# A change to a kernel

A Trainium2 kernel in raw Bass. Each change is traced through the code before it is run; then its result is given, and at the end why.

## The inputs

From the reference program:

~~~python
kernel_name = 'mk_gnn_preln_d4_gnn_r32_41ba97'
~~~

The reference program's inputs, by name, type and shape:

~~~text
x: float32 [3125, 128]
src: int32 [103125]
dst: int32 [103125]
edge_attr_64: float32 [103125, 64]
edge_type_100: int32 [103125]
L0_gnn_msg_w1: float32 [192, 128]
L0_gnn_msg_b1: float32 [128]
L0_gnn_msg_w2: float32 [128, 128]
L0_gnn_msg_b2: float32 [128]
L0_gnn_upd_w1: float32 [256, 128]
L0_gnn_upd_b1: float32 [128]
L0_gnn_upd_w2: float32 [128, 128]
L0_gnn_upd_b2: float32 [128]
L1_gnn_W: float32 [128, 128]
L1_gnn_attn: float32 [256]
L1_gnn_rel_emb: float32 [100, 1]
L2_gnn_W: float32 [128, 128]
L2_gnn_b: float32 [128]
L3_gnn_W_self: float32 [128, 128]
L3_gnn_b_self: float32 [128]
L3_gnn_W_neigh: float32 [128, 128]
L3_gnn_b_neigh: float32 [128]
~~~

## The kernel

This version passes the check below. Parts that the changes do not touch are left out, as marked.

~~~python
from contextlib import ExitStack
import concourse.bass as bass
from concourse import mybir
F32 = mybir.dt.float32
F16 = mybir.dt.float16
BF16 = mybir.dt.bfloat16
I32 = mybir.dt.int32
ALU = mybir.AluOpType
ACT = mybir.ActivationFunctionType
AX = mybir.AxisListType
ds = bass.ds
P = 128
D = 128
N = 3125
NT = -(-N // P)
# ... lines 16 to 19 left out
EC = -(-E // P)
ER = E - (P - 1) * EC
NREL = 100
BINS = NT * NT
ROW = D + 4
CH = 13
NCH = EC // CH
assert EC % (2 * CH) == 0
G = 4
RING = 4
LOOPS = -(-(EC + BINS + NT * (G - 1)) // (G * RING))
TT = LOOPS * RING * G
TCOL = -(-TT // P)
DUMMY = NT * P * NT
# ... lines 34 to 36 left out
INTERNAL = "Internal"
def back(i, k, n):
    return (i + (k - n) // RING if (k - n) // RING else i), (k - n) % RING
def loads(nc, engine, ap, top):
    return nc.values_load_multi_w_load_instructions(
        ap, engines=[engine], min_val=0, max_val=top,
        skip_runtime_bounds_check_because="the table counts bins: its values are in range by construction")[1]
class Chain:
    def __init__(self, eng, sem):
        self.eng, self.sem, self.count, self.i, self.per = eng, sem, 0, None, 0
# ... lines 47 to 51 left out
        self.i, self.per, self.base = i, per, self.count
# ... lines 53 to 58 left out
def build(nc, x, src, dst, ea, et, w1, b1, w2, b2, u1, c1, u2, c2,
          W1, attn, rel, W2, bb2, Ws, bs, Wn, bn, out):
    sortd = nc.dram_tensor("sorted_rows", [TT * P, ROW], F32, kind=INTERNAL).ap()
    ar = nc.dram_tensor("count_matrices", [(NT + 1) * P * NT, 2 * P], F32, kind=INTERNAL).ap()
# ... lines 63 to 65 left out
    with ExitStack() as top:
        def tsb(name, shape, dt=F32):
            return top.enter_context(nc.sbuf_tensor(name, shape, dt))
        def sem(name):
            return top.enter_context(nc.semaphore(name))
# ... lines 71 to 97 left out
        tilei = msb("tilei", [1, 3, TT], I32)
        keep = msb("keep", [P, TT])
        S = msb("S", [P, NT + 1, D + 1])
# ... lines 101 to 151 left out
        with ExitStack() as ctx:
# ... lines 153 to 155 left out
            s_ld = sem("loads")
            s_ms = sem("memsets")
            s_x = sem("x_padding")
# ... lines 159 to 162 left out
            def _(sp):
                sp.wait_ge(s_x, 1)
# ... lines 165 to 186 left out
            def _(dve):
                nc.vector.memset(X[:], 0.0).then_inc(s_x, 1)
# ... lines 189 to 201 left out
        with ExitStack() as srt:
            def sb(name, shape, dt=F32):
                return srt.enter_context(nc.sbuf_tensor(name, shape, dt))
            raw = sb("raw", [P, 3, EC], I32)
            hi = sb("hi", [P, 2, EC], I32)
            lo = sb("lo", [P, 3, EC])
            tile = sb("tile", [P, 2, EC])
            binf = sb("binf", [P, EC])
            iota25 = sb("iota25", [P, NT])
            iota625 = sb("iota625", [P, BINS], F16)
            tri = sb("tri", [P, P], F16)
            ntri = sb("ntri", [P, P], F16)
            typ = sb("typ", [P, EC])
            relt = sb("relt", [P, NREL])
            iotar = sb("iotar", [P, NREL])
            starts = sb("starts", [1, 2, BINS])
            incb = sb("incb", [P, BINS])
            with ExitStack() as ctx:
                SUB = 62
                ohd = ctx.enter_context(nc.sbuf_tensor("ohd", [P, 2, SUB, NT], F16))
                ohs = ctx.enter_context(nc.sbuf_tensor("ohs", [P, 2, SUB, NT], F16))
# ... lines 223 to 227 left out
                dcol = ctx.enter_context(nc.sbuf_tensor("dcol", [P, 1], I32))
# ... lines 229 to 241 left out
                s_w = sem("h_weights")
                s_pc = sem("h_pool_chain")
                s_rt = sem("h_row_totals")
                s_pre = sem("h_prefix")
# ... lines 246 to 265 left out
                def _(act):
                    act.wait_ge(s_ld, 16 * 7)
                    sv = sortd.rearrange("(n p k) w -> n p (k w)", p=P, k=ZR)
                    with act.Fori(0, TT // ZR) as n:
                        act.dma_start(sv[ds(n, 1)].squeeze(0), zrow[:].rearrange("p k w -> p (k w)")).then_inc(s_zd, 16)
                @block.gpsimd
                def _(pool):
# ... lines 273 to 283 left out
                    nc.gpsimd.iota(dcol[:], pattern=[[0, 1]], base=0, channel_multiplier=1).then_inc(s_con, 1)
# ... lines 285 to 292 left out
                def _(dve):
# ... lines 294 to 300 left out
                    link(nc.vector.tensor_single_scalar(raw[:, 0:2, :], raw[:, 0:2, :], P - 1, ALU.bitwise_and))
# ... lines 302 to 305 left out
                    for n in range(EC // SUB):
# ... lines 307 to 309 left out
                        for k, oh in ((0, ohd), (1, ohs)):
# ... lines 311 to 318 left out
                    link(nc.vector.tensor_copy(cnti[:, 0, :], cnt[:, 2, :]))
                    link(nc.vector.tensor_single_scalar(cnti[:, 1, :], cnti[:, 0, :], 7, ALU.logical_shift_right))
                    link(nc.vector.tensor_copy(cnt[:, 2, :], cnti[:, 1, :]))
                    link(nc.vector.tensor_tensor_scan(cnt[:, 3, :], ones[0:NT, 0:NT], cnt[:, 2, :], 0.0, ALU.mult, ALU.add))
                    link(nc.vector.tensor_scalar(cnt[:, 7, 2:3], cnt[:, 3, NT - 1:NT], float(G - 1), None, ALU.add))
                    link(nc.vector.tensor_copy(cnti[:, 0, 0:1], cnt[:, 7, 2:3]))
                    link(nc.vector.tensor_single_scalar(cnti[:, 1, 0:1], cnti[:, 0, 0:1], -G, ALU.bitwise_and))
                    nc.vector.tensor_copy(cnt[:, 7, 0:1], cnti[:, 1, 0:1]).then_inc(s_rt, 1)
                    dve.wait_ge(s_pre, 1)
                    link(nc.vector.tensor_copy(cnt[:, 7, 1:2], pre[:, 0:1]))
                    link(nc.vector.tensor_scalar(cnt[:, 6, :], cnt[:, 3, :], cnt[:, 7, 1:2], None, ALU.add))
                    link(nc.vector.tensor_tensor(cnt[:, 3, :], cnt[:, 6, :], cnt[:, 2, :], ALU.subtract))
                    link(nc.vector.tensor_scalar(cnt[:, 4, :], cnt[:, 3, :], float(P), None, ALU.mult))
                    link(nc.vector.tensor_tensor(cnt[:, 6, NT - 1:NT], cnt[:, 7, 0:1], cnt[:, 7, 1:2], ALU.add))
                    nc.vector.tensor_tensor(cnt[:, 5, :], cnt[:, 4, :], cnt[:, 0, :], ALU.add).then_inc(s_st, 1)
                    with dve.Fori(0, EC // WC) as i:
                        nc.vector.tensor_copy(tw[:, 0, :], typ[:, ds(i * WC, WC)]).then_inc(s_w, 1)
                        dve.wait_ge(s_w, i * 3 + 1)
                        for c in range(WC):
                            last = nc.vector.scalar_tensor_tensor(jw[:, c, :], iotar[:], tw[:, 0, c:c + 1], relt[:],
                                                                  ALU.is_equal, ALU.mult, accum_out=tw[:, 1, c:c + 1])
                        last.then_inc(s_w, 1)
                        dve.wait_ge(s_w, i * 3 + 2)
                        nc.vector.tensor_copy(lo[:, 2, ds(i * WC, WC)], tw[:, 1, :]).then_inc(s_w, 1)
                        dve.wait_ge(s_w, i * 3 + 3)
                    dve.wait_ge(s_bo, 80)
                    for k in range(3):
                        for j in range(TCOL):
                            link(nc.vector.tensor_scalar(junk[:], incb[:], kidx[:, k, j:j + 1], None, ALU.is_le,
                                                         ALU.add, accum_out=table[:, k, j:j + 1]))
                    link(nc.vector.tensor_tensor(table[:, 0, :], table[:, 0, :], table[:, 1, :], ALU.is_equal))
                    link(nc.vector.tensor_tensor(table[:, 2, :], table[:, 2, :], table[:, 1, :], ALU.is_equal))
                    for j in range(TCOL):
                        link(nc.vector.tensor_scalar(junk[:, 0:NT], edges[:], table[:, 1, j:j + 1], None, ALU.is_le,
                                                     ALU.add, accum_out=table[:, 3, j:j + 1]))
                    link(nc.vector.scalar_tensor_tensor(table[:, 1, :], table[:, 3, :], -float(NT), table[:, 1, :],
                                                        ALU.mult, ALU.add))
                    link(nc.vector.scalar_tensor_tensor(junk[:, 0:TCOL], table[:, 3, :], float(P * NT), table[:, 1, :],
                                                        ALU.mult, ALU.add))
                    link(nc.vector.tensor_single_scalar(dcol[:, 0:1], dcol[:, 0:1], 3, ALU.bitwise_and))
                    link(nc.vector.tensor_scalar(dcolf[:], dcol[:], float(DUMMY), None, ALU.add))
                    link(nc.vector.tensor_scalar(junk[:, TCOL:2 * TCOL], junk[:, 0:TCOL], dcolf[:, 0:1], -1.0,
                                                 ALU.subtract, ALU.mult))
                    link(nc.vector.tensor_tensor(junk[:, TCOL:2 * TCOL], junk[:, TCOL:2 * TCOL], table[:, 2, :], ALU.mult))
                    nc.vector.tensor_tensor(table[:, 2, :], junk[:, 0:TCOL], junk[:, TCOL:2 * TCOL], ALU.add).then_inc(s_tb, 1)
                @block.tensor
                def _(pe):
                    for n in range(EC // SUB):
                        pe.wait_ge(s_oh, n + 1)
                        for c in range(SUB):
                            a = n * SUB + c
                            last = nc.tensor.matmul(hist[:, a % 2, 0:NT], ohs[:, n % 2, c, :], ohd[:, n % 2, c, :],
                                                    start=(a < 2), stop=(a >= EC - 2))
                        last.then_inc(s_mm, 1)
                    pe.wait_ge(s_rt, 1)
                    nc.tensor.matmul(pre[:, 0:1], triF[0:NT, 0:NT], cnt[:, 7, 0:1], start=True, stop=True).then_inc(s_pre, 1)
            with ExitStack() as ctx:
                trow = nc.dram_tensor("tile_rows", [4, TCOL * P], F32, kind=INTERNAL).ap()
                tf = ctx.enter_context(nc.sbuf_tensor("tf", [1, 3, TT], F32))
                tT = ctx.enter_context(nc.sbuf_tensor("tT", [TCOL, 4, P], F32))
                tp = ctx.enter_context(nc.psum_tensor("tb_tp", [TCOL, 4, P], F32))
                s_t = sem("tb_transposed")
                s_c = sem("tb_copied")
                s_b = sem("tb_bounce")
                block = ctx.enter_context(nc.Block())
                @block.tensor
                def _(pe):
                    for k in range(4):
                        last = nc.tensor.transpose(tp[:, k, :], table[:, k, :], ident[:])
                    last.then_inc(s_t, 1)
                @block.vector
                def _(dve):
                    dve.wait_ge(s_t, 1)
                    nc.vector.tensor_copy(tT[:], tp[:]).then_inc(s_c, 1)
                    dve.wait_ge(s_b, 80)
                    nc.vector.tensor_copy(tilei[:], tf[:])
                @block.sync
                def _(sp):
                    sp.wait_ge(s_zd, 16 * (TT // ZR))
# ... lines 398 to 400 left out
                    sp.dma_start(keep[:], trow[0, 0:TT].partition_broadcast(P)).then_inc(s_b, 16)
                    for k, r in ((0, 1), (1, 3), (2, 2)):
                        sp.dma_start(tf[:, k, :], trow[r:r + 1, 0:TT]).then_inc(s_b, 16)
                    sp.wait_ge(s_b, 80)
            with ExitStack() as ctx:
# ... lines 406 to 411 left out
                rows = sb2("rows", [P, 2, CH, ROW])
# ... lines 413 to 417 left out
                run = ctx.enter_context(nc.psum_tensor("run", [P, 2, 2 * BANK], F32))
# ... lines 419 to 442 left out
                def _(sp):
                    sp.wait_ge(s_pad, 2)
                    def load(i, h, first):
# ... lines 446 to 448 left out
                        sp.dma_start(ef[0:P - 1, h, :, :],
                                     ea[0:(P - 1) * EC, :].rearrange("(p c) d -> p c d", c=EC)[:, ds(c0, CH), :]).then_inc(s_row[h], 16)
                    def load_last(i, h, n):
                        c0 = (P - 1) * EC + (i * 2 + h) * CH
                        sp.dma_start(ef[P - 1:P, h, 0:n, :], ea[ds(c0, n), :].unsqueeze(0)).then_inc(s_row[h], 16)
# ... lines 454 to 470 left out
                def _(act):
                    act.wait_ge(s_pad, 2)
                    def projected(i, k):
                        h, c = half(k)
                        act.wait_ge(s_q, i * K + k + 1)
                        nc.scalar.activation(rows[:, h, c, 0:D], pe_q[:, k % 2, 0:D], ACT.Copy).then_inc(s_cq, 1)
                    def step(i, first):
                        for k in range(K):
# ... lines 479 to 483 left out
                            if c == 0:
# ... lines 485 to 487 left out
                                nc.scalar.activation(rows[:, h, :, D:D + 3].rearrange("p c k -> p k c"),
                                                     lo[:, :, ds((i * 2 + h) * CH, CH)], ACT.Copy).then_inc(s_idx, 1)
# ... lines 490 to 496 left out
                def _(dve):
                    nc.vector.memset(rows[:], 0.0).then_inc(s_pad, 1)
                    nc.vector.memset(ef[:], 0.0).then_inc(s_pad, 1)
                    def step(i, first):
                        for h in range(2):
# ... lines 502 to 504 left out
                            nc.vector.tensor_copy(binc[:, h, :], binf[:, ds(c0, CH)]).then_inc(s_bin, 1)
# ... lines 506 to 558 left out
                    with pe.Fori(1, BODIES) as i:
                        step(i, False)
                    project(BODIES - 1, K - 1, False)
                @block.gpsimd
                def _(pool):
                    def step(i):
                        for k in range(K):
                            h, c = half(k)
                            if c == 0:
                                pool.wait_ge(s_idx, i * 2 + h + 1)
                            pool.wait_ge(s_cq, i * K + k + 1)
                            pool.wait_ge(s_int, i * K + k + 1)
                            pool.sem_inc(s_go, 1)
                            pool.indirect_dma_start(
                                sortd, bass.IndirectOffsetOnAxis(ap=posi[:, h, c:c + 1], axis=0),
                                rows[:, h, c, :], None).then_inc(s_sc[h], 16)
                    step(0)
                    with pool.Fori(1, BODIES) as i:
                        step(i)
                    for h in range(2):
                        pool.wait_ge(s_sc[h], 16 * CH * BODIES)
        with ExitStack() as ctx:
            def sb(name, shape, dt=F32):
                return ctx.enter_context(nc.sbuf_tensor(name, shape, dt))
            def pb(name, shape, dt=F32):
                return ctx.enter_context(nc.psum_tensor(name, shape, dt))
            PN = sb("PN", [P, NT + 1, 3, D], BF16)
            pr = sb("pr", [P, 2, 2, D])
            iota16 = sb("iota16", [P, P], BF16)
            ident16 = sb("ident16", [P, P], BF16)
            rt = sb("rt", [P, RING, G, ROW])
            ohd = sb("ohd_e", [P, RING, G, P], BF16)
            ohw = sb("ohw_e", [P, RING, G, P])
            ohs = sb("ohs_e", [P, RING, G, P])
            ohs16 = sb("ohs16_e", [P, RING, G, P], BF16)
            dT = sb("dT", [P, 2, G, P], BF16)
# ... lines 595 to 601 stand in the diff
            ps = pb("ps", [P, 2, BANK])
            s_pn = sem("e_pn")
            s_pc = sem("e_pn_copied")
            s_pr = sem("e_pn_parts")
            s_k = sem("e_constants")
            s_rt = [sem("e_rows%d" % r) for r in range(RING)]
            s_od = sem("e_dst_onehots")
            s_os = sem("e_src_onehots")
            s_o3 = sem("e_last_src_onehot")
            s_o16 = sem("e_src_onehots16")
            s_td = sem("e_dst_turned")
            s_cd = sem("e_dst_copied")
            s_x = sem("e_hidden")
            s_pre = sem("e_pre")
            s_y = sem("e_excess")
            s_g = sem("e_leaky")
            s_ow = sem("e_weighted_onehots")
            s_m = sem("e_pair_products")
# ... lines 620 to 626 stand in the diff
            GROUPS = LOOPS * RING
            @block.sync
            def _(sp):
                def load(n, r):
                    sp.dma_start(rt[:, r, :, :], sv[ds(n, 1)].squeeze(0)).then_inc(s_rt[r], 16)
                def step(i, k, more):
                    n = i * RING + k
                    rows = loads(nc, mybir.EngineType.SP, tilei[0:1, 2, ds(n * G, G)], DUMMY + 3)
                    for j in range(G):
                        if more and j == 2:
                            sp.wait_ge(s_pre, n + 2)
                            sp.wait_ge(s_ow, n + 2)
                            sp.wait_ge(s_os, n + 2)
# ... lines 640 to 646 stand in the diff
                sp.wait_ge(s_ow, 1)
                sp.wait_ge(s_os, 1)
                sp.wait_ge(s_o3, 1)
                load(RING, 0)
                with sp.Fori(0, LOOPS - 2) as i:
                    for k in range(RING):
                        step(i, k, True)
                for k in range(RING):
# ... lines 655 to 662 stand in the diff
                    n = i * RING + k
                    pool.wait_ge(s_rt[k], i * 16 + 16)
                    if not first:
                        pool.wait_ge(s_sp, n - RING + 1)
                        pool.wait_ge(s_o16, n - RING + 1)
                    pool.sem_inc(s_go, 1)
                    for j in range(G - 1):
                        last = nc.gpsimd.tensor_scalar(ohs[:, k, j, :], iota128[:], rt[:, k, j, D + 1:D + 2], None, ALU.is_equal)
                    last.then_inc(s_os, 1)
                def leaky(i, k, first):
                    n = i * RING + k
                    pool.wait_ge(s_y, n + 1)
                    if not (first and k < 2):
                        pool.wait_ge(s_sp, n - 1)
                    pool.sem_inc(s_go, 1)
                    nc.gpsimd.tensor_tensor(hid[:, k % 2, :, 0:D], pre[:, k % 2, :, :], excess[:, k % 2, :, :],
                                            ALU.add).then_inc(s_g, 1)
                onehots(0, 0, True)
                for k in range(RING):
                    onehots(*back(0, k, -1), k + 1 < RING)
                    if k:
                        leaky(0, k - 1, True)
                with pool.Fori(1, LOOPS - 1) as i:
                    for k in range(RING):
                        onehots(*back(i, k, -1), False)
                        leaky(*back(i, k, 1), False)
                for k in range(RING):
                    if k + 1 < RING:
                        onehots(LOOPS - 1, k + 1, False)
                    leaky(*back(LOOPS - 1, k, 1), False)
                leaky(LOOPS - 1, RING - 1, False)
            @block.scalar
            def _(act):
                def negative(i, k, first):
                    n = i * RING + k
                    act.wait_ge(s_pre, n + 1)
                    if not (first and k < 2):
                        act.wait_ge(s_g, n - 1)
                    nc.scalar.activation(excess[:, k % 2, :, :], pre[:, k % 2, :, :], ACT.Relu, scale=-0.8).then_inc(s_y, 1)
                def step(i, k, first):
                    n = i * RING + k
                    if not (first and k < 2):
                        act.wait_ge(s_x, n - 1)
                    act.wait_ge(s_td, n + 1)
                    nc.scalar.activation(dT[:, k % 2, :, :], pdt[:, k % 2, 0:G, :], ACT.Copy).then_inc(s_cd, 1)
                    if not (first and k < 1):
                        negative(*back(i, k, 1), first)
                    if not first:
                        act.wait_ge(s_m, 2 * (n - RING) + 2)
                    act.wait_ge(s_os, n + 1)
                    act.wait_ge(s_o3, n + 1)
                    nc.scalar.activation(ohs16[:, k, :, :], ohs[:, k, :, :], ACT.Copy).then_inc(s_o16, 1)
                    for j in range(G):
                        last = nc.scalar.activation(ohw[:, k, j, :], ohd[:, k, j, :], ACT.Copy, scale=rt[:, k, j, D + 2:D + 3])
                    last.then_inc(s_ow, 1)
                for k in range(RING):
                    step(0, k, True)
                with act.Fori(1, LOOPS) as i:
                    for k in range(RING):
                        step(i, k, False)
                negative(LOOPS - 1, RING - 1, False)
            @block.tensor
            def _(pe):
                for t in range(NT):
                    if t >= 2:
                        pe.wait_ge(s_pc, t - 1)
                    nc.tensor.matmul(px[:, t % 2, 0, :], HT[:, t * P:(t + 1) * P], wl["w1a"][:], start=True, stop=False)
                    nc.tensor.matmul(px[:, t % 2, 0, :], ones[0:1, :], brow["b1"][:], start=False, stop=True).then_inc(s_pn, 1)
                pe.wait_ge(s_k, 1)
                def turn(i, k, first):
                    n = i * RING + k
                    pe.wait_ge(s_od, n + 1)
                    if not (first and k < 2):
                        pe.wait_ge(s_cd, n - 1)
# ... lines 737 to 763 stand in the diff
                    if not (first and k < 2):
                        pe.wait_ge(s_sa, n - 1)
                    for j in range(G):
                        last = nc.tensor.matmul(ps[:, k % 2, 0:D + 1], ohs[:, k, j, :], hid[:, k % 2, j, :],
                                                start=(j == 0), stop=(j == G - 1))
                    last.then_inc(s_sp, 1)
# ... lines 770 to 792 stand in the diff
                nc.vector.tensor_copy(ident16[:], ident[:])
                nc.vector.memset(acc[:], 0.0)
                nc.vector.memset(hid[:], 1.0)
                link = Chain(dve, s_pr)
                for t in range(NT):
                    dve.wait_ge(s_pn, t + 1)
                    v = px[:, t % 2, 0, :]
                    link(nc.vector.tensor_copy(PN[:, t, 0, :], v))
                    link(nc.vector.tensor_tensor(pr[:, t % 2, 0, :], v, PN[:, t, 0, :], ALU.subtract))
                    nc.vector.tensor_copy(PN[:, t, 1, :], pr[:, t % 2, 0, :]).then_inc(s_pc, 1)
                    dve.wait_ge(s_pc, t + 1)
                    nc.vector.tensor_tensor(PN[:, t, 2, :], pr[:, t % 2, 0, :], PN[:, t, 1, :], ALU.subtract)
                link(nc.vector.memset(PN[:, NT, :, :], 0.0))
                dve.drain().then_inc(s_k, 1)
                dve.wait_ge(s_k, 1)
                def onehots(i, k, first, js):
                    n = i * RING + k
                    if js[0] == 0:
                        dve.wait_ge(s_rt[k], i * 16 + 16)
                        if not first:
                            dve.wait_ge(s_m, 2 * (n - RING) + 2)
                    for j in js:
                        last = nc.vector.tensor_scalar(ohd[:, k, j, :], iota16[:], rt[:, k, j, D:D + 1], None, ALU.is_equal)
                    if js[-1] == G - 1:
                        last.then_inc(s_od, 1)
                def add(i, k, first):
                    n = i * RING + k
                    dve.wait_ge(s_x, n + 1)
                    if not (first and k < 2):
                        dve.wait_ge(s_g, n - 1)
                    nc.vector.tensor_tensor(pre[:, k % 2, :, :], px[:, k % 2, :, :], rt[:, k, :, 0:D], ALU.add).then_inc(s_pre, 1)
                def collect(i, k, first, j):
# ... lines 825 to 841 stand in the diff
                    Sv = S[:, ds(st, 1), :].squeeze(1)
                    nc.vector.tensor_tensor(Sv, Sv, ps[:, k % 2, 0:D + 1], ALU.add).then_inc(s_sa, 1)
                def source_onehot(i, k, first):
                    n = i * RING + k
                    dve.wait_ge(s_rt[k], i * 16 + 16)
                    if not first:
                        dve.wait_ge(s_sp, n - RING + 1)
                    nc.vector.tensor_scalar(ohs[:, k, G - 1, :], iota128[:], rt[:, k, G - 1, D + 1:D + 2], None,
                                            ALU.is_equal).then_inc(s_o3, 1)
                def step(i, k, first, final):
# ... lines 852 to 870 stand in the diff
                for k in range(RING):
                    step(0, k, True, False)
                with dve.Fori(1, LOOPS - 1) as i:
                    for k in range(RING):
                        step(i, k, False, False)
# ... lines 876 to 886 stand in the diff
            AG = ctx.enter_context(nc.sbuf_tensor("AG", [P, NP], F32))
            Y2 = ctx.enter_context(nc.sbuf_tensor("Y2", [P, 2, BANK], F32))
            c02 = ctx.enter_context(nc.sbuf_tensor("c02", [P, 1], F32))
            tp = ctx.enter_context(nc.psum_tensor("u_tp", [P, 2, BANK], F32))
            tr = ctx.enter_context(nc.psum_tensor("u_tr", [1, 2, BANK], F32))
            mm = ctx.enter_context(nc.psum_tensor("u_mm", [P, 2, BANK], F32))
            po = ctx.enter_context(nc.psum_tensor("u_po", [P, 2, BANK], F32))
            s_t = sem("u_transposed")
            s_tc = sem("u_transposed_copied")
            s_a = sem("u_aggregate")
            s_ac = sem("u_aggregate_copied")
            s_h = sem("u_hidden")
            s_y = sem("u_hidden_02")
            s_hc = sem("u_hidden_done")
            s_o = sem("u_out")
            s_x = sem("u_x")
            s_c = sem("u_bias_02")
            block = ctx.enter_context(nc.Block())
            NC = len(CUTS)
            @block.tensor
            def _(pe):
                def turn(c):
                    a, b = CUTS[c]
                    if c >= 2:
                        pe.wait_ge(s_tc, c - 1)
                    for t in range(a // P, b // P):
                        o = t * P - a
                        nc.tensor.transpose(tp[:, c % 2, o:o + P], S[:, t, 0:D], ident[:])
                        last = nc.tensor.transpose(tr[:, c % 2, o:o + P], S[:, t, D:D + 1], ident[:])
                    last.then_inc(s_t, 1)
                def aggregate(c):
                    a, b = CUTS[c]
                    pe.wait_ge(s_tc, c + 1)
                    if c >= 1:
                        pe.wait_ge(s_hc, c)
                    nc.tensor.matmul(mm[:, 0, 0:b - a], wl["w2"][:], ST[:, a:b], start=True, stop=False)
                    nc.tensor.matmul(mm[:, 0, 0:b - a], brow["b2"][:], OD[:, a:b], start=False, stop=True).then_inc(s_a, 1)
                def hidden(c):
                    a, b = CUTS[c]
                    nc.tensor.matmul(mm[:, 1, 0:b - a], wl["u1a"][:], HT[:, a:b], start=True, stop=False)
                    pe.wait_ge(s_ac, c + 1)
                    nc.tensor.matmul(mm[:, 1, 0:b - a], wl["u1b"][:], AG[:, a:b], start=False, stop=True).then_inc(s_h, 1)
                def out_tiles(c):
                    a, b = CUTS[c]
                    pe.wait_ge(s_hc, c + 1)
                    for t in range(a // P, b // P):
                        if t >= 2:
                            pe.wait_ge(s_x, t - 1)
# ... lines 935 to 937 left out
                for c in range(NC):
# ... lines 939 to 941 left out
                    hidden(c)
# ... lines 943 to 954 left out
            def _(dve):
# ... lines 956 to 961 left out
                for c, (a, b) in enumerate(CUTS):
# ... lines 963 to 967 left out
                    for t in range(a // P, b // P):
                        dve.wait_ge(s_o, t + 1)
                        nc.vector.tensor_tensor(X[:, t, :], X[:, t, :], po[:, t % 2, 0:D], ALU.add).then_inc(s_x, 1)
        mid.close()
        layernorm(1)
        arv = ar.rearrange("(s p q) c -> s p q c", p=P, q=NT)
        HALF = [(0, 12), (12, NT)]
        with ExitStack() as lay:
# ... lines 976 to 980 left out
            with ExitStack() as ctx:
# ... lines 982 to 997 left out
                def _(sp):
                    with nc.allow_non_contiguous_dma(reason="the attention vector as two columns"):
# ... lines 1000 to 1034 left out
            with ExitStack() as ctx:
# ... lines 1036 to 1045 left out
                def _(sp):
                    def load(s, h):
                        a, b = HALF[h]
                        sp.dma_start(ab[:, a:b, :], arv[ds(s, 1), :, a:b, 0:P].squeeze(0)).then_inc(s_ld[h], 16)
# ... lines 1050 to 1057 left out
                def _(dve):
                    def step(s, first):
                        for h, (a, b) in enumerate(HALF):
# ... lines 1061 to 1063 left out
                            nc.vector.tensor_scalar(tm[:, a:b, :], ab[:, a:b, :], 0.0, ss[:, 2, ds(s, 1)], ALU.is_gt,
# ... lines 1065 to 1082 left out
            with ExitStack() as ctx:
                mc = ctx.enter_context(nc.sbuf_tensor("mc", [P, 3, NT], F32))
                dm = ctx.enter_context(nc.sbuf_tensor("dm", [P, 2 * NT], F32))
                dT = ctx.enter_context(nc.sbuf_tensor("dmT", [2 * NT, P], F32))
# ... lines 1087 to 1092 left out
                s_m = sem("x_rows")
# ... lines 1094 to 1099 left out
                def _(pe):
# ... lines 1101 to 1109 left out
                    pe.wait_ge(s_m, 1)
                    nc.tensor.transpose(pr[:, 0:P], dm[:], ident[:]).then_inc(s_mt, 1)
                @block.vector
                def _(dve):
# ... lines 1114 to 1125 left out
                    nc.vector.scalar_tensor_tensor(dm[:, NT:2 * NT], sd[:], 0.01, mc[:, 2, :], ALU.mult,
                                                   ALU.subtract).then_inc(s_m, 1)
                    dve.wait_ge(s_mt, 1)
                    nc.vector.tensor_copy(dT[:], pr[:, 0:P]).then_inc(s_mc, 1)
                @block.sync
                def _(sp):
                    sp.wait_ge(s_mc, 1)
                    sp.dma_start(nodes_row.rearrange("a (t p) -> (a t) p", p=P), dT[:]).then_inc(s_b, 16)
# ... lines 1134 to 1137 left out
            with ExitStack() as ctx:
# ... lines 1139 to 1153 left out
                s_w = sem("w_stationary")
# ... lines 1155 to 1166 left out
                def _(sp):
                    def load(s, h):
                        a, b = HALF[h]
                        sp.dma_start(arb[:, a:b, :, :].rearrange("p q a d -> p (q a d)"),
                                     arv[ds(s, 1), :, a:b, :].squeeze(0).rearrange("p q c -> p (q c)")).then_inc(s_ld[h], 16)
# ... lines 1172 to 1179 left out
                def _(act):
                    def step(s, first):
                        for h, (a, b) in enumerate(HALF):
# ... lines 1183 to 1186 left out
                            nc.scalar.activation(ex[:, h, 0:b - a, :], RBv[:, 0, a:b, :], ACT.Exp,
                                                 bias=ss[:, 0, ds(s, 1)]).then_inc(s_e, 1)
                            nc.scalar.activation(tmp2[:, a:b, :], RBv[:, 1, a:b, :], ACT.Exp,
                                                 bias=ss[:, 1, ds(s, 1)]).then_inc(s_e, 1)
# ... lines 1191 to 1193 left out
                        nc.scalar.activation(hw[:], H[:, ds(s, 1), :].squeeze(1), ACT.Copy).then_inc(s_w, 1)
# ... lines 1195 to 1229 left out
                def _(pe):
                    def step(s, first, final):
                        pe.wait_ge(s_w, s + 1)
                        seen = -1
                        for h, a, b in PIECES:
# ... lines 1235 to 1238 left out
                            last = nc.tensor.matmul(num[:, c, a - c * BANK:b - c * BANK], hw[:],
                                                    rx[:].rearrange("p q d -> p (q d)")[:, a:b],
                                                    start=first, stop=final, skip_group_check=True)
# ... lines 1242 to 1248 left out
            with ExitStack() as ctx:
# ... lines 1250 to 1255 left out
                s_x = sem("q_x")
                block = ctx.enter_context(nc.Block())
                @block.tensor
                def _(pe):
# ... lines 1260 to 1262 left out
                    for t in range(NT):
                        if t >= 2:
                            pe.wait_ge(s_x, t - 1)
                        nc.tensor.matmul(po[:, t % 2, 0:D], DG[:, t * P:(t + 1) * P], wl["W1"][:], start=True, stop=True).then_inc(s_o, 1)
                @block.vector
                def _(dve):
# ... lines 1269 to 1272 left out
                    for t in range(NT):
                        dve.wait_ge(s_o, t + 1)
                        nc.vector.scalar_tensor_tensor(X[:, t, :], po[:, t % 2, 0:D], rden[:, t:t + 1], X[:, t, :],
                                                       ALU.mult, ALU.add).then_inc(s_x, 1)
        layernorm(2)
        def gather_product(tag, scale, AGT):
            with ExitStack() as ctx:
# ... lines 1280 to 1283 left out
                s_ld = [sem("g_load%d_" % r + tag) for r in range(R)]
                s_w = sem("g_stationary" + tag)
# ... lines 1286 to 1288 left out
                with nc.Block() as block:
                    @block.sync
                    def _(sp):
                        def load(s, r):
                            sp.dma_start(ab[:, r, :, :], arv[ds(s, 1), :, :, 0:P].squeeze(0)).then_inc(s_ld[r], 16)
# ... lines 1294 to 1300 left out
                    def _(act):
                        def step(i, first):
                            for r in range(R):
# ... lines 1304 to 1306 left out
                                src = H[:, ds(i * R + r, 1), :].squeeze(1)
                                nc.scalar.activation(hw[:, r, :], src, ACT.Copy,
                                                     scale=1.0 if scale is None else scale[:, ds(i * R + r, 1)]).then_inc(s_w, 1)
# ... lines 1310 to 1313 left out
                    def _(pe):
                        def step(i, first, final):
                            for r in range(R):
                                pe.wait_ge(s_w, i * R + r + 1)
                                pe.wait_ge(s_ld[r], i * 16 + 16)
                                for c, (a, b) in enumerate(CUTS):
                                    last = nc.tensor.matmul(num[:, c, 0:b - a], hw[:, r, :],
                                                            ab[:, r, :, :].rearrange("p q d -> p (q d)")[:, a:b],
                                                            start=first and r == 0, stop=final and r == R - 1,
# ... lines 1323 to 1329 left out
        with ExitStack() as lay:
# ... lines 1331 to 1404 left out
            with ExitStack() as ctx:
# ... lines 1406 to 1415 left out
                s_x = sem("f_x")
# ... lines 1417 to 1436 left out
                def _(dve):
# ... lines 1438 to 1440 left out
                    for t in range(NT):
# ... lines 1442 to 1444 left out
                        nc.vector.scalar_tensor_tensor(X[:, t, :], Z[:, t % 2, :], 0.0, X[:, t, :], ALU.max,
                                                       ALU.add).then_inc(s_x, 1)
                @block.sync
                def _(sp):
                    for a in range(0, NT - 1, 6):
                        b = min(a + 6, NT - 1)
                        sp.wait_ge(s_x, b)
                        sp.dma_start(out[a * P:b * P, :].rearrange("(t p) d -> p t d", p=P), X[:, a:b, :]).then_inc(s_out, 16)
                    sp.wait_ge(s_x, NT)
# ... lines 1454 to 1473 left out
~~~

## The check

Each version is built for the chip and then run in the instruction-level simulator with its race detector on. The run must end, and the outputs must be finite and agree with the reference within bounds. A version can fail by a data race, a semaphore race, a deadlock, NaN or inf, wrong values, a read of memory that it has not written, or a refusal by the build. The simulator fills memory that was never written with NaN and refuses most reads of bytes that still belong to an earlier tile.

## Change 1, to the kernel above

~~~diff
--- before.py
+++ after.py
@@ -595,7 +595,7 @@
             pre = sb("pre_e", [P, 2, G, P])
             excess = sb("excess", [P, 2, G, P])
             hid = sb("hid", [P, 2, G, D + 1])
-            acc = sb("acc", [P, G, 2 * P])
+            acc = sb("acc", [P, 2, G, 2 * P])
             pdt = pb("pdt", [P, 2, 2 * G, P], BF16)
             px = pb("px", [P, 2, G, P])
             pm = pb("pm", [P, 2, 2, 2 * P])
@@ -620,7 +620,7 @@
             s_acc = sem("e_accumulated")
             s_sp = sem("e_group_sums")
             s_sa = sem("e_sums_added")
-            s_w = [sem("e_written%d" % k) for k in range(G)]
+            s_w = [[sem("e_written%d_%d" % (p, j)) for j in range(G)] for p in range(2)]
             s_go = sem("e_pool_passed")
             block = ctx.enter_context(nc.Block())
             sv = sortd.rearrange("(n j p) w -> n p j w", p=P, j=G)
@@ -640,7 +640,7 @@
                             sp.wait_ge(s_o3, n + 2)
                             load(n + 1 + RING, (k + 1) % RING)
                         sp.wait_ge(s_acc, n * G + j + 1)
-                        sp.dma_start(ar[ds(rows[j], P, NT), :], acc[:, j, :]).then_inc(s_w[j], 16)
+                        sp.dma_start(ar[ds(rows[j], P, NT), :], acc[:, k % 2, j, :]).then_inc(s_w[k % 2][j], 16)
                 for r in range(RING):
                     load(r, r)
                 sp.wait_ge(s_pre, 1)
@@ -655,8 +655,9 @@
                     step(LOOPS - 2, k, k < RING - 1)
                 for k in range(RING):
                     step(LOOPS - 1, k, False)
-                for k in range(G):
-                    sp.wait_ge(s_w[k], 16 * TT // G)
+                for p in range(2):
+                    for j in range(G):
+                        sp.wait_ge(s_w[p][j], 16 * LOOPS * RING // 2)
             @block.gpsimd
             def _(pool):
                 def onehots(i, k, first):
@@ -737,27 +738,34 @@
                     for j in range(G):
                         last = nc.tensor.transpose(pdt[:, k % 2, j, :], ohd[:, k, j, :], ident16[:])
                     last.then_inc(s_td, 1)
-                def hidden(i, k, first):
-                    n = i * RING + k
-                    dt = loads(nc, mybir.EngineType.PE, tilei[0:1, 0, ds(n * G, G)], NT)
-                    pe.wait_ge(s_cd, n + 1)
-                    if not (first and k < 2):
-                        pe.wait_ge(s_pre, n - 1)
+                def tiles(hid_of, pair_of, first):
+                    if hid_of:
+                        ih, kh = hid_of
+                        nh = ih * RING + kh
+                        dt = loads(nc, mybir.EngineType.PE, tilei[0:1, 0, ds(nh * G, G)], NT)
+                        pe.wait_ge(s_cd, nh + 1)
+                        if not (first and kh < 2):
+                            pe.wait_ge(s_pre, nh - 1)
+                    if pair_of:
+                        ip, kp = pair_of
+                        m = ip * RING + kp
+                        pe.wait_ge(s_ow, m + 1)
                     for j in range(G):
-                        for part in range(3):
-                            last = nc.tensor.matmul(px[:, k % 2, j, :], dT[:, k % 2, j, :],
-                                                    PN[:, ds(dt[j], 1), part, :].squeeze(1), start=(part == 0), stop=(part == 2))
-                    last.then_inc(s_x, 1)
-                def pair(i, k, first, q):
-                    n = i * RING + k
-                    if q == 0:
-                        pe.wait_ge(s_ow, n + 1)
-                    if not (first and k < 1):
-                        pe.wait_ge(s_acc, (n - 1) * G + 2 * q + 2)
-                    for j in (2 * q, 2 * q + 1):
-                        nc.tensor.matmul(pm[:, q, j % 2, 0:P], ohs16[:, k, j, :], ohd[:, k, j, :], start=True, stop=True)
-                        last = nc.tensor.matmul(pm[:, q, j % 2, P:2 * P], ohs[:, k, j, :], ohw[:, k, j, :], start=True, stop=True)
-                    last.then_inc(s_m, 1)
+                        if pair_of:
+                            q = j // 2
+                            if j % 2 == 0 and not (first and kp < 1):
+                                pe.wait_ge(s_acc, (m - 1) * G + 2 * q + 2)
+                            nc.tensor.matmul(pm[:, q, j % 2, 0:P], ohs16[:, kp, j, :], ohd[:, kp, j, :], start=True, stop=True)
+                            last = nc.tensor.matmul(pm[:, q, j % 2, P:2 * P], ohs[:, kp, j, :], ohw[:, kp, j, :],
+                                                    start=True, stop=True)
+                            if j % 2:
+                                last.then_inc(s_m, 1)
+                        if hid_of:
+                            for part in range(3):
+                                last = nc.tensor.matmul(px[:, kh % 2, j, :], dT[:, kh % 2, j, :],
+                                                        PN[:, ds(dt[j], 1), part, :].squeeze(1), start=(part == 0), stop=(part == 2))
+                            if j == G - 1:
+                                last.then_inc(s_x, 1)
                 def group_sums(i, k, first):
                     n = i * RING + k
                     pe.wait_ge(s_g, n + 1)
@@ -770,23 +778,19 @@
                 def step(i, k, first):
                     one, two = not (first and k < 1), not (first and k < 2)
                     turn(i, k, first)
+                    if one:
+                        tiles(back(i, k, 1), back(i, k, 2) if two else None, first)
                     if two:
-                        pair(*back(i, k, 2), first, 0)
-                    if one:
-                        hidden(*back(i, k, 1), first)
-                    if two:
-                        pair(*back(i, k, 2), first, 1)
                         group_sums(*back(i, k, 2), first)
                 for k in range(RING):
                     step(0, k, True)
                 with pe.Fori(1, LOOPS) as i:
                     for k in range(RING):
                         step(i, k, False)
-                hidden(LOOPS - 1, RING - 1, False)
-                for k in (RING - 2, RING - 1):
-                    pair(LOOPS - 1, k, False, 0)
-                    pair(LOOPS - 1, k, False, 1)
-                    group_sums(LOOPS - 1, k, False)
+                tiles((LOOPS - 1, RING - 1), (LOOPS - 1, RING - 2), False)
+                group_sums(LOOPS - 1, RING - 2, False)
+                tiles(None, (LOOPS - 1, RING - 1), False)
+                group_sums(LOOPS - 1, RING - 1, False)
             @block.vector
             def _(dve):
                 nc.vector.tensor_copy(iota16[:], iota128[:])
@@ -825,17 +829,19 @@
                     n = i * RING + k
                     if j % 2 == 0:
                         dve.wait_ge(s_m, 2 * n + j // 2 + 1)
-                    if not (first and k < 1):
-                        dve.wait_ge(s_w[j], n * 16)
+                    if not (first and k < 2):
+                        dve.wait_ge(s_w[k % 2][j], (i * 2 + k // 2) * 16)
                     if not (first and k < 1 and j < 1):
                         dve.wait_ge(s_acc, n * G + j)
                     at = n * G + j
-                    nc.vector.scalar_tensor_tensor(acc[:, j, :], acc[:, (j - 1) % G, :],
+                    before = acc[:, k % 2, j - 1, :] if j else acc[:, (k - 1) % 2, G - 1, :]
+                    nc.vector.scalar_tensor_tensor(acc[:, k % 2, j, :], before,
                                                    keep[:, at:at + 1] if isinstance(at, int) else keep[:, ds(at, 1)],
                                                    pm[:, j // 2, j % 2, :], ALU.mult, ALU.add).then_inc(s_acc, 1)
-                def sums(i, k, first):
+                def place(i, k):
+                    return loads(nc, mybir.EngineType.DVE, tilei[0:1, 1, ds((i * RING + k) * G, 1)], NT)[0]
+                def sums(i, k, first, st):
                     n = i * RING + k
-                    st = loads(nc, mybir.EngineType.DVE, tilei[0:1, 1, ds(n * G, 1)], NT)[0]
                     dve.wait_ge(s_sp, n + 1)
                     if not (first and k < 1):
                         dve.wait_ge(s_sa, n)
@@ -852,19 +858,24 @@
                     one, two, three = (not (first and k < n) for n in (1, 2, 3))
                     if two:
                         collect(*back(i, k, 2), first, 0)
-                    if three:
-                        sums(*back(i, k, 3), first)
+                    if not (final and k == RING - 1):
+                        source_onehot(*back(i, k, -1), first and k + 1 < RING)
                     if two:
                         collect(*back(i, k, 2), first, 1)
-                    if not (final and k == RING - 1):
-                        source_onehot(*back(i, k, -1), first and k + 1 < RING)
                     if one:
                         add(*back(i, k, 1), first)
-                    for js, j in (((0, 1), 2), ((2, 3), 3)):
-                        if not (final and k >= RING - 2):
-                            onehots(*back(i, k, -2), first and k + 2 < RING, js)
-                        if two:
-                            collect(*back(i, k, 2), first, j)
+                    if three:
+                        st = place(*back(i, k, 3))
+                    if not (final and k >= RING - 2):
+                        onehots(*back(i, k, -2), first and k + 2 < RING, (0, 1))
+                    if two:
+                        collect(*back(i, k, 2), first, 2)
+                    if three:
+                        sums(*back(i, k, 3), first, st)
+                    if two:
+                        collect(*back(i, k, 2), first, 3)
+                    if not (final and k >= RING - 2):
+                        onehots(*back(i, k, -2), first and k + 2 < RING, (2, 3))
                 onehots(0, 0, True, (0, 1, 2, 3))
                 onehots(0, 1, True, (0, 1, 2, 3))
                 source_onehot(0, 0, True)
@@ -876,11 +887,11 @@
                 for k in range(RING):
                     step(LOOPS - 1, k, False, True)
                 add(LOOPS - 1, RING - 1, False)
-                sums(LOOPS - 1, RING - 3, False)
+                sums(LOOPS - 1, RING - 3, False, place(LOOPS - 1, RING - 3))
                 for k in (RING - 2, RING - 1):
                     for j in range(G):
                         collect(LOOPS - 1, k, False, j)
-                    sums(LOOPS - 1, k, False)
+                    sums(LOOPS - 1, k, False, place(LOOPS - 1, k))
         with ExitStack() as ctx:
             ST = ctx.enter_context(nc.sbuf_tensor("ST", [P, NP], F32))
             OD = ctx.enter_context(nc.sbuf_tensor("OD", [1, NP], F32))
~~~

### Trace

1. Hunks in order.
 - `acc` becomes `[P, 2, G, 2 * P]`, so 4096 bytes per partition become 8192.
 - `s_w` becomes 2 x 4 semaphores instead of 4.
 - The SP store reads `acc[:, k % 2, j, :]` and raises `s_w[k % 2][j]`.
 - The SP tail waits on eight semaphores.
 - PE: `hidden` and `pair` merge into `tiles`, which alternates banks `pm` and `px`. The PE step and tail follow it.
 - DVE: `collect` has a new slot, wait and `before`. `sums` is split into `place` and `sums`. The step is reordered, and the tail passes `place`.

2. Counts on `s_w`. Groups n = i*4+k of one parity number LOOPS*RING/2, each adding 16, so the tail value `16 * LOOPS * RING // 2` is exact. In `collect`, n=2 (i=0,k=2) waits `(0*2+1)*16` = 16, the store of group 0. n=7 (i=1,k=3) waits 3*16 = 48 on parity 1: groups 1, 3 and 5. At the last group, n//2 earlier stores of that parity are awaited. Successive stores on one semaphore are separated because `collect(n, j)` waits for n-2 before its `s_acc` lets SP issue n. The full count is therefore never met by a mixed pair of stores.

3. Does `before` name the right slot? For j=0,k=0 it is `acc[:, (0 - 1) % 2, 3, :]`, parity 1. The previous group has k=3, also parity 1. For n=0 it reads zero from `nc.vector.memset(acc[:], 0.0)`, which covers both halves before `dve.drain()`. Read after write is held by `dve.wait_ge(s_acc, n * G + j)`. Slot reuse in SBUF is held by step 2. This part closes.

4. PE banks. `pm` per q holds 2*256*4 = 2048 bytes, one bank; `px` per parity holds 4*128*4 = 2048, one bank. Does alternation break an accumulation group? The three `part` matmuls for one j are contiguous, and the pair matmuls between them go to `pm`, so a `start` clears no open group. Bank q=0 of group m is rewritten after `s_acc >= (m-1)*4+2`, and q=1 after `(m-1)*4+4`, both on `j % 2 == 0`. DVE reads q=0 after the `s_m` raised at j=1, and q=1 after j=3: values 2m+1 and 2m+2, as `collect` waits. The Trainium skill's TensorE page has MATMULs completing in program order, so one increment on the last covers the pair. `px` is guarded by `s_pre >= nh-1`, which is add(nh-2).

5. Could the merged waits deadlock? At step s, PE needs `s_cd >= s`, `s_pre >= s-2`, `s_ow >= s-1`, and `s_acc` through collect(s-3,3).
 - add(s-3) is in DVE step s-2, and collect(s-3,3) is in step s-1.
 - ACT's dT copy for s-1 needs `s_x >= s-2` from PE step s-2 and turn(s-1) from PE step s-1.
 - None needs DVE step s, so collect(s-2,0) is served.
 - For first trips, PE step 1 does only hidden(0); step 2 does pair(0) with hidden(1), with `kp < 1` skipping `s_acc`.
 - The tail gives hidden(last) with pair(last-1), then pair(last), with `group_sums` after each. All groups are present once.

6. DVE order. source_onehot(s+1) now precedes collect(s-2,1). It waits `s_sp >= s-2`, group_sums(s-3), in PE step s-1, fed by leaky(s-3), negative(s-3) and add(s-3), the last in DVE step s-2. No cycle. add(s-1) waits `s_x >= s`, raised at the end of PE step s, which needs nothing of DVE step s. onehots(s+2) waits `s_m >= 2*(s-2)+2`, also PE step s. Its load was issued in SP group s-3 at j=2, behind `s_pre`, `s_ow`, `s_os` and `s_o3` at s-1, all earlier. The delayed `s_od` is first used by turn(s+2).

7. Do loads overwrite `rt` early? Load n+5 takes slot (n+1)%4 after the add, one-hots and weighting of n+1, by the four waits at n+2. The ohd copy is covered through `s_od`, `s_td` and `s_ow`. This closes. `place` moves only a table load earlier; `tilei` is finished before this block. The tail passes a fresh `place` each time.

8. Destination of the stores. The removed wait `dve.wait_ge(s_w[j], n * 16)` also ordered store (n-1, j) before store (n, j). Do those two ever hit the same DRAM bytes? The target is `ar[ds(rows[j], P, NT), :]`, with rows from `tilei[0:1, 2, ...]`. That comes from `table[:, 2, :]`, which is junk + (junk - dcolf)*(-1)*flag, so it equals `dcolf` where the flag is 1. `dcolf` is (partition & 3) + DUMMY. The transposed table lays tile t at column*128 + partition, so t & 3 equals the partition & 3. With t = 4n+j the dummy row is DUMMY + j for every n. There are four dummy sets, one per j, with no parity.

9. Are flagged tiles in adjacent groups real? The flag compares two bin counts for a tile, marking one whose bin continues into another tile. E is left out, but EC is a multiple of 26 (assert) and divides evenly into chunks of `SUB = 62` as `EC // SUB` must cover it. The smallest such EC is 806, about 103,000 edges over 625 bins, about 165 per bin, hence commonly two tiles of 128. Starting from an even tile, dummy and real alternate, so tiles t and t+4 are often both dummies, in groups n-1 and n at the same j. Both then write `ar` rows DUMMY+j, DUMMY+j+25, and so on.

10. Is there another order between the two stores? Before the change: store(n-1,j) complete, `s_w[j] >= n*16`, collect(n,j), `s_acc`, store(n,j). Now collect(n,j) waits only on `s_w[n % 2][j]`, whose stores end at n-2. SP waits on `s_acc`, `s_pre`, `s_ow`, `s_os` and `s_o3`. The first follows the collects, whose waits all name parity n for group n and parity n-1 only up to n-3. The other four come from the add and the one-hots, none waiting on a store. Nothing carries completion of store n-1. Both are SP DMAs, and the Trainium skill's DMA page says that DMAs through the same engine or queue are not ordered; only the completion semaphore orders them. The write pair is unordered.

11. Values and space. Dummy rows lie past row NT*P*NT, and the later `arv[ds(s, 1)]` reads appear to take real source tiles, so numbers would likely survive. SBUF grows by 4 KiB, and the semaphores by four; neither total can be formed from the printed lines.

12. Weighing. PE merging, counts, slots and DVE order hold. The fault is that doubled SBUF slots still share four DRAM dummy destinations: consecutive groups' stores to DUMMY+j have no order. It recurs whenever tiles t and t+4 are both non-final, which the bin sizes make common. The forecast is a data race in DRAM on `ar`. The remaining doubt is whether the detector counts two stores of one queue as unordered.

Verdict before the run: it fails with a data race (chance of passing: 17 in 100).

### Result

The version failed with a data race.

~~~text
RaceCondition: Single-core race (core 0)
WRITE(count_matrices) without proper synchronization with prior op WRITE(count_matrices) that updates e_written0_1 to 16, but this WRITE only waited on e_written0_1 >= 0. Both are SDMA packets (numbered per (queue, engine) ring, over the whole run, in the order their producers registered them): prior is packets on HWDGE queue of SP (qSPDynamicHW) engines 0,1,2,3,4,5,6,7,8,9,10,11,12,13,14,15 (#166 on engine 0); current is packets on HWDGE queue of SP (qSPDynamicHW) engines 0,1,2,3,4,5,6,7,8,9,10,11,12,13,14,15 (#171 on engine 0): same ring (engine 0), but no packet from #166 up to (not includi [cut]
Prior Instruction I-3329 :  SP DMACopy out=[dt.float32@count_matrices_set:R[SP_tmp_3327][[6400, 128], [1, 256]], R64[SP_bcreg1_lo:SP_bcreg1_hi]] in=[dt.float32@acc_set+256:[[2048, 128], [1, 256]], R64[SP_bcreg1_lo:SP_bcreg1_hi]] queue=qSPDynamicHW mode=Copy oob_is_err=True cce_op=AluOpType.bypass single_packet=False ant_dge_precooked=True  update:S[e_written0_1]+=16
Current Instruction I-3393 :  SP DMACopy out=[dt.float32@count_matrices_set:R[SP_tmp_3391][[6400, 128], [1, 256]], R64[SP_bcreg1_lo:SP_bcreg1_hi]] in=[dt.float32@acc_set+1280:[[2048, 128], [1, 256]], R64[SP_bcreg1_lo:SP_bcreg1_hi]] queue=qSPDynamicHW mode=Copy oob_is_err=True cce_op=AluOpType.bypass single_packet=False ant_dge_precooked=True  update:S[e_written1_1]+=16
~~~

## Trying a fix

Steps 8 to 10 found this fault: `prior` stores from `acc_set+256`, group 0 at j=1, and raises `e_written0_1`; `current` stores from `acc_set+1280`, group 1 at j=1, with nothing awaited. A repair needs eight dummy rows, separated by parity, so doubled slots keep their overlap.

~~~diff
--- before.py
+++ after.py
@@ -356,5 +356,5 @@
                     link(nc.vector.scalar_tensor_tensor(junk[:, 0:TCOL], table[:, 3, :], float(P * NT), table[:, 1, :],
                                                         ALU.mult, ALU.add))
-                    link(nc.vector.tensor_single_scalar(dcol[:, 0:1], dcol[:, 0:1], 3, ALU.bitwise_and))
+                    link(nc.vector.tensor_single_scalar(dcol[:, 0:1], dcol[:, 0:1], 2 * G - 1, ALU.bitwise_and))
                     link(nc.vector.tensor_scalar(dcolf[:], dcol[:], float(DUMMY), None, ALU.add))
                     link(nc.vector.tensor_scalar(junk[:, TCOL:2 * TCOL], junk[:, 0:TCOL], dcolf[:, 0:1], -1.0,
@@ -632,5 +632,5 @@
                 def step(i, k, more):
                     n = i * RING + k
-                    rows = loads(nc, mybir.EngineType.SP, tilei[0:1, 2, ds(n * G, G)], DUMMY + 3)
+                    rows = loads(nc, mybir.EngineType.SP, tilei[0:1, 2, ds(n * G, G)], DUMMY + 2 * G - 1)
                     for j in range(G):
                         if more and j == 2:
~~~

Tile 4n+j masked by 7 gives 4*(n % 2)+j, so adjacent groups get separate dummy rows. Group n-2 reuses them, but its completion is awaited by `collect` before `s_acc` releases the store. NT is 25, so offsets up to 7 stay inside the extra block of `ar` under stride NT, with no new memory. The risks are a left-out use of `dcol` and a later fault in the reordered engines that the early race hid; both look small. Chance of passing: 88 in 100.

The patched version passed the check.

The run confirms that dummy rows split by parity remove the race, and no later fault showed in the simulator; the patched version was not run on a chip. It cures the fault and gives up nothing of the change: slots, semaphores and overlap stay. The message leaves the row registers unresolved, but only rows of flagged tiles moved, so both writes came from flagged tiles. The raised bound was not tested alone. The try says that a repair needs eight dummy rows, that is, eight sets of `P` rows. They are one repair and not the only one: a wait in SP for the previous group's store at the same j would also order the two writes, but it would give up the overlap between them.

## Why change 1 failed

The deciding rule comes from the message and the Trainium skill's DMA page: sharing an engine or queue does not order the writes of two DMAs, a wait on the first one's completion semaphore does. Before the change, `dve.wait_ge(s_w[j], n * 16)` made each collect wait for the previous group's store, and `s_acc` passed that on to SP.

On a chip the writes are truly unordered, but they land in the spare last block. The reader loop bounds are left out, so that it stays unread is likely; then only the checker objects. Not run.

The trace in hindsight. Steps 8 and 10 decided it and hold.

Step 6 is false in "raised at the end of PE step s": `s_x` rises inside `tiles`, before `group_sums`. The no-cycle finding stands.

Step 9 rested on the left-out `kidx` lines and an estimate. Its 806 = lcm(26, 62) and about 165 edges per bin recount correctly, but the reported pair is j=1, odd tiles 1 and 5. Step 11 guessed the reader bounds.

The doubt in step 12 is settled: the message counts two stores of the same SP ring as unordered.

To carry over. When a source buffer and its completion semaphores are split by parity, check whether the old wait also ordered writes to a shared destination, dummy or discard rows included, and whether that destination is split by the same parity or another wait still orders its writes.
